# A change to a kernel

A Trainium2 kernel in Tile. Each change is traced through the code before it is run; then its result is given, and at the end why.

## The inputs

From the reference program:

~~~python
kernel_name = 'mk_sandwich_d1_jaxref_r4_c457a6'
~~~

The reference program's inputs, by name, type and shape:

~~~text
L0_attn_x: float32 [1, 4096, 256]
L0_attn_w_attn: float32 [768, 256]
L0_attn_b_attn: float32 [768]
L0_attn_la_attn: float32 [32, 256]
L0_attn_lb_attn: float32 [768, 32]
L0_attn_w_proj: float32 [256, 256]
L0_attn_b_proj: float32 [256]
L0_attn_la_proj: float32 [32, 256]
L0_attn_lb_proj: float32 [256, 32]
L0_ffn_qweights: int32 [6, 256, 256]
L0_ffn_scales: float32 [6, 256, 16]
L0_ffn_biases: float32 [6, 256]
L0_ffn_lora_a: float32 [6, 32, 256]
L0_ffn_lora_b: float32 [6, 256, 32]
L0_ffn_ln_gamma: float32 [3, 256]
L0_ffn_ln_beta: float32 [3, 256]
~~~

## The kernel

This version passes the check below.

~~~python
from contextlib import ExitStack
from itertools import chain
import concourse.bass as bass
import concourse.tile as tile
from concourse import mybir
from concourse._compat import with_exitstack
from concourse.bass import ds, ts
from concourse.masks import make_identity
F32 = mybir.dt.float32
I32 = mybir.dt.int32
F32R = mybir.dt.float32r
AF = mybir.ActivationFunctionType
ALU = mybir.AluOpType
AX = mybir.AxisListType
PSUM = bass.MemoryType.PSUM
DRAM = bass.MemoryType.DRAM
P = 128
NEG = -3.0e38
EPS = 1e-5
LEAD = 5
@with_exitstack
def tile_layer(
    ctx: ExitStack,
    tc: tile.TileContext,
    x: bass.AP,
    w_attn_t: bass.AP,
    b_attn: bass.AP,
    la_attn: bass.AP,
    lb_attn_t: bass.AP,
    w_proj_t: bass.AP,
    b_proj: bass.AP,
    la_proj: bass.AP,
    lb_proj_t: bass.AP,
    qweights: bass.AP,
    scales: bass.AP,
    biases: bass.AP,
    lora_a: bass.AP,
    lora_b_t: bass.AP,
    ln_gamma: bass.AP,
    ln_beta: bass.AP,
    out: bass.AP,
):
    nc = tc.nc
    T, C = x.shape
    H, HD, R = 16, 16, 32
    G = H // 4
    CH = 512
    NT = CH // P
    NCH = T // CH
    NC = C // P
    NB = ln_gamma.shape[0]
    GS = C // scales.shape[2]
    VW = HD + 1
    LORA_SCALE = 0.5
    SM_SCALE = 1.0 / 4.0
    const = ctx.enter_context(tc.tile_pool(name="const", bufs=1))
    small = ctx.enter_context(tc.tile_pool(name="small", bufs=3))
    dram = ctx.enter_context(tc.tile_pool(name="dram", bufs=1, space=DRAM))
    first = ctx.enter_context(ExitStack())
    kv = first.enter_context(tc.tile_pool(name="kv", bufs=1))
    work = first.enter_context(tc.tile_pool(name="work", bufs=2))
    stacks = first.enter_context(tc.tile_pool(name="stacks", bufs=2))
    ps_sc = first.enter_context(tc.tile_pool(name="ps_sc", bufs=3, space=PSUM))
    ps_av = first.enter_context(tc.tile_pool(name="ps_av", bufs=1, space=PSUM))
    ps_m = first.enter_context(tc.tile_pool(name="ps_m", bufs=1, space=PSUM))
    def misc():
        return ps_m.tile([P, 512], F32, tag="misc", name="misc")
    def stage(shape, dtype=F32):
        return work.tile(shape, dtype, tag="p", name="stage", bufs=4)
    ident = const.tile([P, P], F32, name="ident")
    make_identity(nc, ident)
    mask = const.tile([P, 1, P], F32, name="mask")
    nc.gpsimd.memset(mask, 0.0)
    nc.gpsimd.affine_select(
        out=mask[:, 0, :],
        in_=mask[:, 0, :],
        pattern=[[-1, P]],
        compare_op=ALU.is_ge,
        fill=NEG,
        base=0,
        channel_multiplier=1,
    )
    neg_half = const.tile([P, NT], F32, name="neg_half")
    nc.gpsimd.memset(neg_half, -0.5)
    maxima = [const.tile([P, NT, 2, HD * 4], F32, name=f"maxima{i}") for i in range(2)]
    for t in maxima:
        nc.gpsimd.memset(t, 0.0)
    ones = const.tile([P, 2, P], F32R, name="ones")
    xs = {}
    def load_x(ch):
        xs[ch] = work.tile([P, NT, C], F32, tag="x", name="x_sb", bufs=2)
        nc.sync.dma_start(xs[ch], x[ts(ch, CH), :].rearrange("(t p) c -> p t c", p=P))
    load_x(0)
    la_a = work.tile([R, 2, C], F32, tag="y", name="la_a", bufs=2)
    nc.scalar.dma_start(la_a[:, 0, :], la_attn)
    nc.scalar.dma_start(la_a[:, 1, :], la_proj)
    nc.vector.tensor_scalar(la_a, la_a, LORA_SCALE, None, ALU.mult)
    lb_a = work.tile([R, 4 * C], F32, tag="tok", name="lb_a", bufs=2)
    nc.scalar.dma_start(lb_a[:, 0 : 3 * C], lb_attn_t)
    nc.scalar.dma_start(lb_a[:, 3 * C :], lb_proj_t)
    w_qkv = const.tile([P, NC, 3 * C], F32, name="w_qkv")
    w_p = const.tile([P, NC, C], F32, name="w_p")
    for i in range(4):
        raw = stage([P, NC, C])
        src = w_proj_t if i == 3 else w_attn_t[:, ts(i, C)]
        nc.scalar.dma_start(raw, src.rearrange("(c p) o -> p c o", p=P))
        for c in range(NC):
            ps = misc()[:, :C]
            nc.tensor.matmul(
                ps,
                lhsT=la_a[:, i // 3, ts(c, P)],
                rhs=lb_a[:, ts(i, C)],
                start=True,
                stop=True,
            )
            dst = w_p[:, c, :] if i == 3 else w_qkv[:, c, ts(i, C)]
            nc.vector.tensor_tensor(dst, ps, raw[:, c, :], ALU.add)
    b_rows = work.tile([8, P], F32, tag="o", name="b_rows", bufs=2)
    nc.gpsimd.memset(b_rows, 0.0)
    nc.scalar.dma_start(b_rows[0:4, :], b_attn[0 : 2 * C].rearrange("(i p) -> i p", p=P))
    b_qk = const.tile([P, 4], F32, name="b_qk")
    ps = misc()
    nc.tensor.transpose(ps[:, :4], b_rows[0:4, :], ident[:4, :4])
    nc.vector.tensor_copy(b_qk, ps[:, :4])
    where = const.tile([P, 2], F32, name="where")
    picks = ident.rearrange("p (i q) -> p i q", i=2)
    for p in range(2):
        nc.vector.tensor_reduce(
            where[:, p : p + 1], picks[:, :, ds(2 * p, 2)], AX.XY, ALU.add
        )
    nc.vector.tensor_copy(ones, where.rearrange("p (a b) -> p a b", b=1).to_broadcast([P, 2, P]))
    b_v = const.tile([P, C], F32, name="b_v")
    nc.scalar.dma_start(b_v, b_attn[ds(2 * C, C)].partition_broadcast(P))
    b_p = const.tile([P, 1, C], F32, name="b_p")
    nc.scalar.dma_start(b_p[:, 0, :], b_proj.partition_broadcast(P))
    b_f1 = const.tile([P, NB, C], F32, name="b_f1")
    for b in range(NB):
        nc.scalar.dma_start(b_f1[:, b, :], biases[2 * b].partition_broadcast(P))
    f_rows = work.tile([3 * NB, C], F32, tag="xnT", name="f_rows", bufs=2)
    nc.scalar.dma_start(f_rows[0:NB, :], ln_gamma)
    nc.scalar.dma_start(f_rows[NB : 2 * NB, :], ln_beta)
    for b in range(NB):
        nc.scalar.dma_start(f_rows[2 * NB + b : 2 * NB + b + 1, :], biases[2 * b + 1 : 2 * b + 2, :])
    f_vecs = const.tile([P, NC, 3 * NB], F32, name="f_vecs")
    ps = misc()
    for c in range(NC):
        nc.tensor.transpose(
            ps[:, ts(c, 3 * NB)], f_rows[:, ts(c, P)], ident[: 3 * NB, : 3 * NB]
        )
    nc.vector.tensor_copy(f_vecs.rearrange("p c n -> p (c n)"), ps[:, : NC * 3 * NB])
    w_f = [const.tile([P, NC, C], F32, name=f"w_f{i}") for i in range(2 * NB)]
    def ffn_weight(i):
        raw = stage([P, NC, C], I32)
        nc.sync.dma_start(raw, qweights[i].rearrange("(c p) d -> p c d", p=P))
        sc = small.tile([P, NC * C // GS, 1], F32, tag="sc", name="sc", bufs=2)
        for c in range(NC):
            n = C // GS
            nc.sync.dma_start(sc[:, ts(c, n), 0], scales[i, ts(c, P), :])
        lab = work.tile([R, 2, C], F32, tag="y", name="lab", bufs=2)
        nc.sync.dma_start(lab[:, 0, :], lora_a[i])
        nc.sync.dma_start(lab[:, 1, :], lora_b_t[i])
        w = stage([P, NC * C // GS, GS])
        nc.gpsimd.tensor_scalar(
            w.rearrange("p g e -> p (g e)"),
            raw.rearrange("p c d -> p (c d)"),
            1.0 / 7.5,
            -1.0,
            ALU.mult,
            ALU.add,
        )
        nc.gpsimd.tensor_tensor(w, w, sc.to_broadcast([P, NC * C // GS, GS]), ALU.mult)
        wv = w.rearrange("p (c g) e -> p c (g e)", c=NC)
        yield
        for c in range(NC):
            ps = misc()[:, :C]
            nc.tensor.matmul(
                ps, lhsT=lab[:, 0, ts(c, P)], rhs=lab[:, 1, :], start=True, stop=False
            )
            for o in range(NC):
                nc.tensor.matmul(
                    ps[:, ts(o, P)],
                    lhsT=wv[:, o, ts(c, P)],
                    rhs=ident,
                    start=False,
                    stop=o == NC - 1,
                )
            nc.scalar.copy(w_f[i][:, c, :], ps)
            yield
    def row_stats(src):
        st = small.tile([P, NT, 6], F32, tag="st", name="st")
        mv = small.tile([P, NT, 2], F32, tag="mv", name="mv")
        for t in range(NT):
            nc.vector.bn_stats(st[:, t, :], src[:, t, :])
            nc.vector.bn_aggr(mv[:, t, :], st[:, t, :])
        rstd = small.tile([P, NT], F32, tag="rstd", name="rstd")
        nc.vector.tensor_scalar(rstd, mv[:, :, 1], EPS, None, ALU.add)
        nc.gpsimd.tensor_tensor(rstd, rstd, neg_half, ALU.pow)
        return mv, rstd
    def normalize(dst, src, mv, rstd):
        for t in range(NT):
            nc.vector.tensor_scalar(
                dst[:, t, :],
                src[:, t, :],
                mv[:, t, 0:1],
                rstd[:, t : t + 1],
                ALU.subtract,
                ALU.mult,
            )
    def to_features(src, c):
        ps = misc()
        for t in range(NT):
            nc.tensor.transpose(ps[:, ts(t, P)], src[:, t, ts(c, P)], ident)
        return ps
    def tok():
        return work.tile([P, NT, C], F32, tag="tok", name="tok", bufs=2)
    vs, ys = {}, {}
    kds, qds, qss, kss = {}, {}, {}, {}
    def project(xnT, i, dst):
        for f in range(NC):
            halves = [
                work.tile([P, CH], F32R, tag=f"half{n}", name=f"half{n}", bufs=2) for n in range(2)
            ]
            ps = misc()
            for c in range(NC):
                nc.tensor.matmul(
                    ps,
                    lhsT=w_qkv[:, c, ds(i * C + f * P, P)],
                    rhs=xnT[:, c, :],
                    start=c == 0,
                    stop=c == NC - 1,
                )
            bias = b_qk[:, 2 * i + f : 2 * i + f + 1]
            nc.scalar.activation(halves[0], ps, AF.Identity, bias=bias, scale=1.0)
            nc.vector.scalar_tensor_tensor(
                halves[1],
                ps,
                bias,
                halves[0].bitcast(F32),
                ALU.add,
                ALU.subtract,
            )
            rows = dst.rearrange("(h r d) t -> h d r t", r=4, d=HD)
            for h in range(P // HD):
                to = rows[f * P // HD + h]
                for n in range(2):
                    half = halves[n].bitcast(F32)[ts(h, HD), :].rearrange("d (r t) -> d r t", r=1)
                    nc.sync.dma_start(
                        (to[:, n::2, :] if i else to[:, ts(n, 2), :]).bitcast(F32),
                        half.to_broadcast([HD, 2, CH]),
                    )
            yield
    def fetch(tag, src, g, bufs):
        t = stacks.tile([P, 2, CH], F32R, tag=tag, name=tag, bufs=bufs)
        nc.sync.dma_start(
            t.bitcast(F32), src.rearrange("(g p r) t -> g r p t", g=G, p=2)[g].bitcast(F32)
        )
        return t
    def prep(ch):
        if ch not in xs:
            load_x(ch)
        mv, rstd = row_stats(xs[ch])
        yield
        xn = tok()
        normalize(xn, xs[ch], mv, rstd)
        yield
        xnT = work.tile([P, NC, CH], F32, tag="xnT", name="xnT", bufs=2)
        for c in range(NC):
            nc.scalar.copy(xnT[:, c, :], to_features(xn, c))
            yield
        qds[ch] = dram.tile([4 * C, CH], F32R, tag="qd", name="qd", bufs=2)
        kds[ch] = dram.tile([4 * C, CH], F32R, name=f"kd{ch}")
        vs[ch] = kv.tile([P, NT, H * VW + HD], F32, name=f"v{ch}")
        yield from project(xnT, 0, qds[ch])
        yield from project(xnT, 1, kds[ch])
        v = vs[ch]
        heads = v[:, :, : H * VW].rearrange("p t (h e) -> p t h e", e=VW)
        nc.gpsimd.memset(heads[:, :, :, HD : HD + 1], 1.0)
        nc.gpsimd.memset(v[:, :, H * VW :], 0.0)
        for t0 in range(0, NT, 2):
            ps = misc().rearrange("p (t o) -> p t o", t=2)
            for i in range(2):
                for c in range(NC):
                    nc.tensor.matmul(
                        ps[:, i, :],
                        lhsT=xnT[:, c, ts(t0 + i, P)],
                        rhs=w_qkv[:, c, 2 * C :],
                        start=c == 0,
                        stop=c == NC - 1,
                    )
            for i in range(2):
                nc.vector.tensor_tensor(
                    heads[:, t0 + i, :, 0:HD],
                    ps[:, i, :].rearrange("p (h d) -> p h d", d=HD),
                    b_v.rearrange("p (h d) -> p h d", d=HD),
                    ALU.add,
                )
            yield
    mss = {}
    def maxima_of(ch, g):
        qs = qss[ch, g] = fetch("qs", qds[ch], g, 3)
        ks = kss[ch, g] = {}
        parts = small.tile([P, NT, 4, NCH], F32, tag="parts", name="parts", bufs=2)
        for kc in [ch, *range(ch)]:
            ks[kc] = fetch("ks", kds[kc], g, 12)
            for t in range(NT):
                w = CH if kc < ch else (t + 1) * P
                for pair in range(2):
                    ps = ps_sc.tile([P, 2, 512], F32, tag="sc", name="sc_max")
                    for i in range(2):
                        rows = ds(64 * i, 64)
                        nc.tensor.matmul(
                            ps[:, i, :w],
                            lhsT=qs[rows, pair, ts(t, P)],
                            rhs=ks[kc][rows, pair, :w],
                            start=True,
                            stop=True,
                        )
                    if kc == ch:
                        nc.vector.tensor_tensor(
                            ps[:, :, ts(t, P)],
                            ps[:, :, ts(t, P)],
                            mask.to_broadcast([P, 2, P]),
                            ALU.add,
                        )
                    nc.vector.tensor_reduce(
                        parts[:, t, 2 * pair : 2 * pair + 2, kc], ps[:, :, :w], AX.X, ALU.max
                    )
                    if (kc, t, pair) != (max(ch - 1, 0), NT - 1, 1):
                        yield
        top = small.tile([P, NT, 4], F32, tag="top", name="top", bufs=2)
        nc.vector.tensor_reduce(
            top.rearrange("p t j -> p (t j)"),
            parts.rearrange("p t j k -> p (t j) k")[:, :, : ch + 1],
            AX.X,
            ALU.max,
            negate=True,
        )
        high = small.tile([P, NT, 4], F32R, tag="high", name="high", bufs=2)
        nc.vector.tensor_copy(high, top)
        m = maxima[(ch * G + g) % 2]
        for pair in range(2):
            for n in range(2):
                dst = m[:, :, :, 2 * pair + n]
                a = top[:, :, ds(2 * pair, 2)]
                h = high.bitcast(F32)[:, :, ds(2 * pair, 2)]
                if n == 0:
                    nc.vector.tensor_copy(dst, h)
                else:
                    nc.vector.tensor_tensor(dst, a, h, ALU.subtract)
        yield
    def spread_maxima(ch, g):
        m = maxima[(ch * G + g) % 2]
        ps = misc()
        for t in range(NT):
            nc.tensor.transpose(
                ps[:, ts(t, P)], m[:, t, :, :].rearrange("p i e -> p (i e)"), ident
            )
        ms = work.tile([P, CH], F32R, tag="ms", name="ms", bufs=2)
        nc.vector.tensor_copy(ms, ps)
        mss[ch, g] = ms
    avs, outs, yds = {}, {}, {}
    def key_tiles(ch):
        return [*range(NT * ch, NT * (ch + 1)), *range(NT * ch)]
    def first_query(ch, kt):
        return max(0, kt - NT * ch) * P
    def scores(ch, g, kt, pair):
        qs, ks, ms = qss[ch, g], kss[ch, g], mss[ch, g]
        c0 = first_query(ch, kt)
        ps = ps_sc.tile([P, 2, 512], F32, tag="sc", name="sc_exp")
        for i in range(2):
            rows = ds(64 * i, 64)
            nc.tensor.matmul(
                ps[:, i, c0:],
                lhsT=ks[kt // NT][rows, pair, ts(kt % NT, P)],
                rhs=qs[rows, pair, c0:],
                start=True,
                stop=False,
            )
        for i in range(2):
            rows = ds(64 * i, 64)
            nc.tensor.matmul(
                ps[:, i, c0:],
                lhsT=ones[rows, pair, :],
                rhs=ms[rows, c0:],
                start=False,
                stop=True,
            )
        pr = work.tile([P, 2, CH], F32, tag="p", name="probs", bufs=4)
        nc.scalar.activation(pr[:, :, c0:], ps[:, :, c0:], AF.Exp, scale=SM_SCALE)
        if kt >= NT * ch:
            nc.gpsimd.affine_select(
                out=pr[:, :, ds(c0, P)],
                in_=pr[:, :, ds(c0, P)],
                pattern=[[0, 2], [1, P]],
                compare_op=ALU.is_ge,
                fill=0.0,
                base=0,
                channel_multiplier=-1,
            )
        return pr
    def values(ch, g, kt, probs, a=0, b=2):
        order = key_tiles(ch)
        if kt == order[0]:
            avs[ch, g] = ps_av.tile([P, CH], F32, tag="av", name="av")
        av = avs[ch, g]
        c0 = first_query(ch, kt)
        lo, hi = (c0 + i * (CH - c0) // 2 for i in (a, b))
        for j in range(4):
            nc.tensor.matmul(
                av[ts(j, 32), lo:hi],
                lhsT=vs[kt // NT][:, kt % NT, ds((4 * g + j) * VW, 32)],
                rhs=probs[j // 2][:, j % 2, lo:hi],
                start=kt == order[0],
                stop=kt == order[-1],
            )
        if kt == order[-1] and b == 2:
            o = outs[ch, g] = work.tile([P, CH], F32, tag="o", name="o", bufs=2)
            nc.scalar.copy(o, avs.pop((ch, g)))
    def finish(ch, g):
        o = outs.pop((ch, g))
        ps = misc()
        for t in range(NT):
            nc.tensor.transpose(ps[:, ts(t, P)], o[:, ts(t, P)], ident)
        rows = ps.rearrange("p (t j e) -> p t j e", t=NT, e=32)
        rden = small.tile([P, NT, 4, 1], F32, tag="rden", name="rden", bufs=2)
        nc.vector.reciprocal(rden, rows[:, :, :, HD : HD + 1])
        if g == 0:
            ys[ch] = work.tile([P, NT, C], F32, tag="y", name="y", bufs=2)
        nc.vector.tensor_tensor(
            ys[ch][:, :, ts(g, 4 * HD)].rearrange("p t (j d) -> p t j d", d=HD),
            rows[:, :, :, 0:HD],
            rden.to_broadcast([P, NT, 4, HD]),
            ALU.mult,
        )
        if g == G - 1:
            yds[ch] = dram.tile([P, NT, C], F32, name=f"yd{ch}")
            nc.sync.dma_start(yds[ch], ys.pop(ch))
    def tail(ch, work, psum):
        def banks():
            return psum.tile([P, 2, 512], F32, tag="ps", name="ps")
        def tok(name):
            return work.tile([P, NT, C], F32, tag=name, name=name)
        def features(name, src):
            ps = banks()
            for c in range(NC):
                for t in range(NT):
                    nc.tensor.transpose(ps[:, c, ts(t, P)], src[:, t, ts(c, P)], ident)
            return ps
        def linear(srcT, w):
            ps = banks().rearrange("p b (t o) -> p (b t) o", t=2)
            for t in range(NT):
                for c in range(NC):
                    nc.tensor.matmul(
                        ps[:, t, :],
                        lhsT=srcT[:, c, ts(t, P)],
                        rhs=w[:, c, :],
                        start=c == 0,
                        stop=c == NC - 1,
                    )
            return ps
        def fm():
            return work.tile([P, NC, CH], F32, tag="fm", name="fm")
        y = tok("y")
        nc.sync.dma_start(y, yds[ch])
        xt = tok("xt")
        nc.sync.dma_start(xt, x[ts(ch, CH), :].rearrange("(t p) c -> p t c", p=P))
        yT = fm()
        nc.scalar.copy(yT, features("yT", y))
        yield
        a = tok("u")
        nc.vector.tensor_tensor(a, linear(yT, w_p), b_p.to_broadcast([P, NT, C]), ALU.add)
        normalize(a, a, *row_stats(a))
        nc.gpsimd.tensor_tensor(xt, xt, a, ALU.add)
        yield
        h = tok("y")
        normalize(h, xt, *row_stats(xt))
        hT = work.tile([P, NC, CH], F32, tag="hT", name="hT")
        nc.scalar.copy(hT, features("hT", h))
        yield
        for b in range(NB):
            u = tok("u")
            nc.vector.tensor_tensor(
                u,
                linear(hT, w_f[2 * b]),
                b_f1[:, b : b + 1, :].to_broadcast([P, NT, C]),
                ALU.add,
            )
            normalize(u, u, *row_stats(u))
            yield
            gT = fm()
            ps = features("uT", u)
            for c in range(NC):
                nc.scalar.activation(
                    gT[:, c, :],
                    ps[:, c, :],
                    AF.Gelu,
                    bias=f_vecs[:, c, NB + b : NB + b + 1],
                    scale=f_vecs[:, c, b : b + 1],
                )
            yield
            ps = banks()
            for o in range(NC):
                for c in range(NC):
                    nc.tensor.matmul(
                        ps[:, o, :],
                        lhsT=w_f[2 * b + 1][:, c, ts(o, P)],
                        rhs=gT[:, c, :],
                        start=c == 0,
                        stop=c == NC - 1,
                    )
            for o in range(NC):
                nc.vector.scalar_tensor_tensor(
                    hT[:, o, :],
                    ps[:, o, :],
                    f_vecs[:, o, 2 * NB + b : 2 * NB + b + 1],
                    hT[:, o, :],
                    ALU.add,
                    ALU.add,
                )
            yield
        z = tok("u")
        ps = banks().rearrange("p b (t c) -> p (b t) c", t=2)
        for t in range(NT):
            for c in range(NC):
                nc.tensor.transpose(ps[:, t, ts(c, P)], hT[:, c, ts(t, P)], ident)
        nc.scalar.copy(z, ps)
        normalize(z, z, *row_stats(z))
        nc.gpsimd.tensor_tensor(z, z, xt, ALU.add)
        nc.sync.dma_start(out[ts(ch, CH), :].rearrange("(t p) c -> p t c", p=P), z)
    def run(steps):
        for _ in steps:
            pass
    run(prep(0))
    groups = [(ch, g) for ch in range(NCH) for g in range(G)]
    begin = [0]
    for ch, _ in groups:
        begin.append(begin[-1] + 2 * NT * (ch + 1))
    dues = []
    for n, (ch, g) in enumerate(groups):
        since, until = (max(0, begin[i] - LEAD) if i >= 0 else 0 for i in (n - 1, n))
        steps = 2 * NT * (ch + 1)
        dues += [since + i * (until - since) // steps for i in range(steps)]
    stream = chain.from_iterable(maxima_of(*group) for group in groups)
    with tc.manual_schedule(engines={mybir.EngineType.PE}):
        made = 0
        def maxima_until(half):
            nonlocal made
            while made < len(dues) and dues[made] <= half:
                next(stream)
                made += 1
        for _ in range(2 * NT):
            next(stream)
            made += 1
        spread_maxima(0, 0)
        waiting = None
        for n, (ch, g) in enumerate(groups):
            nk = NT * (ch + 1)
            if g == 0:
                others, due, done = iter(()), 0, 0
                if ch + 1 < NCH:
                    others = prep(ch + 1)
                    due = 11
                if 1 <= ch <= 2 * NB:
                    others = chain(others, ffn_weight(ch - 1))
                    due += 3
                turns = G * nk - nk - LEAD
            for i, kt in enumerate(key_tiles(ch)):
                half = begin[n] + 2 * i
                now = due * min(g * nk + i + 1, turns) // turns - done
                done += now
                whole = now or waiting is None or i < 2 or waiting[2] in range(NT * ch, nk)
                probs = [scores(ch, g, kt, 0)]
                if whole and i:
                    probs.append(scores(ch, g, kt, 1))
                maxima_until(half)
                if waiting:
                    values(*waiting, 0, 2 if whole else 1)
                if i == 2 and n:
                    finish(*groups[n - 1])
                if len(probs) < 2:
                    probs.append(scores(ch, g, kt, 1))
                maxima_until(half + 1)
                if not whole:
                    values(*waiting, 1, 2)
                for _ in range(now):
                    next(others, None)
                if i == nk - 2 and n + 1 < len(groups):
                    spread_maxima(*groups[n + 1])
                waiting = (ch, g, kt, probs)
        values(*waiting)
        finish(*groups[-1])
    first.close()
    wide = 4
    work = ctx.enter_context(tc.tile_pool(name="wide", bufs=wide))
    psum = ctx.enter_context(tc.tile_pool(name="ps", bufs=4, space=PSUM))
    with tc.manual_schedule(engines={mybir.EngineType.PE}):
        queue = [tail(ch, work, psum) for ch in range(NCH)]
        active, turn = [], 0
        while queue or active:
            if queue and len(active) < wide and turn % 4 == 0:
                active.append(queue.pop(0))
            turn += 1
            for steps in list(active):
                if next(steps, "end") == "end":
                    active.remove(steps)
_SHAPE = (1, 4096, 256)
def kernel(**inputs):
    import concourse.bacc as bacc
    import numpy as np
    from concourse.bass_utils import run_bass_kernel_spmd
    a = {k.split("_", 2)[2]: np.asarray(v) for k, v in inputs.items()}
    given = {
        "x": a["x"].reshape(_SHAPE[1:]),
        "w_attn_t": a["w_attn"].T,
        "b_attn": a["b_attn"],
        "la_attn": a["la_attn"],
        "lb_attn_t": a["lb_attn"].T,
        "w_proj_t": a["w_proj"].T,
        "b_proj": a["b_proj"],
        "la_proj": a["la_proj"],
        "lb_proj_t": a["lb_proj"].T,
        "qweights": a["qweights"],
        "scales": a["scales"],
        "biases": a["biases"],
        "lora_a": a["lora_a"],
        "lora_b_t": a["lora_b"].transpose(0, 2, 1),
        "ln_gamma": a["ln_gamma"],
        "ln_beta": a["ln_beta"],
    }
    nc = bacc.Bacc("TRN2", target_bir_lowering=False, num_devices=1)
    arrays, args = {}, []
    for name, v in given.items():
        v = np.ascontiguousarray(v)
        arrays[f"in_{name}_dram"] = v
        args.append(
            nc.dram_tensor(
                f"in_{name}_dram", v.shape, mybir.dt.from_np(v.dtype), kind="ExternalInput"
            ).ap()
        )
    args.append(nc.dram_tensor("out_dram", _SHAPE[1:], F32, kind="ExternalOutput").ap())
    with tile.TileContext(nc) as tc:
        tile_layer(tc, *args)
    r = run_bass_kernel_spmd(nc, [arrays], core_ids=[0])
    return r.results[0]["out_dram"].reshape(_SHAPE)
~~~

## The check

Each version is built for the chip and then run in the instruction-level simulator with its race detector on. The run must end, and the outputs must be finite and agree with the reference within bounds. A version can fail by a data race, a semaphore race, a deadlock, NaN or inf, wrong values, a read of memory that it has not written, or a refusal by the build. The simulator fills memory that was never written with NaN and refuses most reads of bytes that still belong to an earlier tile. Tile gives a tile its slot at its first write; tiles of one tag take their slots in the order in which the code first writes them, while other ready work may be reordered; a deadlock over slots is found when the kernel is built. The race detector takes semaphore waits and drains, with what follows from them, as order. Queue order serves between TensorE's matmuls and transposes, except in the row-tile case below; on another engine it does not order a compute instruction's write after an earlier compute instruction's read, whatever the distance. It also counts as data races, when nothing orders them, two engines on one PSUM bank and 32-partition quadrant, reads included; two matmuls from different row tiles of one tiling mode into one bank and quadrant; and two Pool instructions in which different Q7 cores both read or both write the same 16 partitions, the cores being counted from each operand's start partition. A wait on an engine's compute instruction covers its earlier compute instructions. Most reads of SBUF or PSUM bytes last written under another tensor's name are refused, padding included.

## Change 1, to the kernel above

~~~diff
--- before.py
+++ after.py
@@ -66,7 +66,7 @@
     def misc():
         return ps_m.tile([P, 512], F32, tag="misc", name="misc")
     def stage(shape, dtype=F32):
-        return work.tile(shape, dtype, tag="p", name="stage", bufs=4)
+        return work.tile(shape, dtype, tag="p", name="stage", bufs=6)
     ident = const.tile([P, P], F32, name="ident")
     make_identity(nc, ident)
     mask = const.tile([P, 1, P], F32, name="mask")
@@ -385,7 +385,7 @@
                 start=False,
                 stop=True,
             )
-        pr = work.tile([P, 2, CH], F32, tag="p", name="probs", bufs=4)
+        pr = work.tile([P, 2, CH], F32, tag="p", name="probs", bufs=6)
         nc.scalar.activation(pr[:, :, c0:], ps[:, :, c0:], AF.Exp, scale=SM_SCALE)
         if kt >= NT * ch:
             nc.gpsimd.affine_select(
@@ -398,13 +398,11 @@
                 channel_multiplier=-1,
             )
         return pr
-    def values(ch, g, kt, probs, a=0, b=2):
+    def values(ch, g, kt, probs, lo, hi):
         order = key_tiles(ch)
         if kt == order[0]:
             avs[ch, g] = ps_av.tile([P, CH], F32, tag="av", name="av")
         av = avs[ch, g]
-        c0 = first_query(ch, kt)
-        lo, hi = (c0 + i * (CH - c0) // 2 for i in (a, b))
         for j in range(4):
             nc.tensor.matmul(
                 av[ts(j, 32), lo:hi],
@@ -413,7 +411,7 @@
                 start=kt == order[0],
                 stop=kt == order[-1],
             )
-        if kt == order[-1] and b == 2:
+        if kt == order[-1] and hi == CH:
             o = outs[ch, g] = work.tile([P, CH], F32, tag="o", name="o", bufs=2)
             nc.scalar.copy(o, avs.pop((ch, g)))
     def finish(ch, g):
@@ -542,17 +540,52 @@
         dues += [since + i * (until - since) // steps for i in range(steps)]
     stream = chain.from_iterable(maxima_of(*group) for group in groups)
     with tc.manual_schedule(engines={mybir.EngineType.PE}):
-        made = 0
+        made, fills, run = 0, 0, 0
+        jobs, small_steps, others, pending = [], [], iter(()), 0
+        def next_values(columns):
+            while jobs and columns > 0 and jobs[0][0] <= fills:
+                _, ch, g, kt, probs, lo = jobs.pop(0)
+                hi = CH if kt == NT * ch else min(CH, lo + columns)
+                values(ch, g, kt, probs, lo, hi)
+                columns -= hi - lo
+                if hi < CH:
+                    jobs.insert(0, (0, ch, g, kt, probs, hi))
+                elif kt == key_tiles(ch)[-1]:
+                    small_steps.append((fills + 4, finish, (ch, g)))
+        def used():
+            nonlocal fills, run, pending
+            fills += 1
+            run += 1
+            if run < 3:
+                return
+            run = 0
+            behind = sum(CH - job[-1] for job in jobs)
+            done = True
+            if pending > 0:
+                next(others, None)
+                pending -= 1
+            elif small_steps and small_steps[0][0] <= fills:
+                _, step, group = small_steps.pop(0)
+                step(*group)
+            else:
+                done = False
+            if not done or behind > 3 * CH // 2:
+                next_values(384 if behind <= 3 * CH // 2 else 512)
         def maxima_until(half):
             nonlocal made
             while made < len(dues) and dues[made] <= half:
                 next(stream)
                 made += 1
+                if made in ends:
+                    small_steps.append((fills + 4, spread_maxima, groups[ends[made]]))
+                used()
+        ends = {}
+        for n, (ch, _) in enumerate(groups):
+            ends[sum(2 * NT * (c + 1) for c, _ in groups[: n + 1])] = n
         for _ in range(2 * NT):
             next(stream)
             made += 1
         spread_maxima(0, 0)
-        waiting = None
         for n, (ch, g) in enumerate(groups):
             nk = NT * (ch + 1)
             if g == 0:
@@ -564,31 +597,29 @@
                     others = chain(others, ffn_weight(ch - 1))
                     due += 3
                 turns = G * nk - nk - LEAD
+            for late in [job for job in small_steps if job[2] == (ch, g)]:
+                small_steps.remove(late)
+                late[1](*late[2])
             for i, kt in enumerate(key_tiles(ch)):
-                half = begin[n] + 2 * i
                 now = due * min(g * nk + i + 1, turns) // turns - done
                 done += now
-                whole = now or waiting is None or i < 2 or waiting[2] in range(NT * ch, nk)
-                probs = [scores(ch, g, kt, 0)]
-                if whole and i:
-                    probs.append(scores(ch, g, kt, 1))
-                maxima_until(half)
-                if waiting:
-                    values(*waiting, 0, 2 if whole else 1)
-                if i == 2 and n:
-                    finish(*groups[n - 1])
-                if len(probs) < 2:
-                    probs.append(scores(ch, g, kt, 1))
-                maxima_until(half + 1)
-                if not whole:
-                    values(*waiting, 1, 2)
-                for _ in range(now):
+                pending += now
+                probs = []
+                for pair in range(2):
+                    probs.append(scores(ch, g, kt, pair))
+                    if pair:
+                        jobs.append((fills + 3, ch, g, kt, probs, first_query(ch, kt)))
+                    used()
+                    maxima_until(begin[n] + 2 * i + pair)
+            if g == G - 2 and pending:
+                for _ in range(pending):
                     next(others, None)
-                if i == nk - 2 and n + 1 < len(groups):
-                    spread_maxima(*groups[n + 1])
-                waiting = (ch, g, kt, probs)
-        values(*waiting)
-        finish(*groups[-1])
+                pending = 0
+        while jobs:
+            fills += 3
+            next_values(CH)
+        for _, step, group in small_steps:
+            step(*group)
     first.close()
     wide = 4
     work = ctx.enter_context(tc.tile_pool(name="wide", bufs=wide))
~~~

### Trace

1. The hunks in order:
   - `stage` and `probs`: tag `p` in `work` goes from 4 to 6 slots of 4096 B.
   - `values` takes `lo, hi` directly. The `o` copy now fires on `hi == CH`.
   - New `jobs`, `small_steps`, `pending`, `fills`, `run`, with `next_values` and `used`. Values matmuls, prep steps, `finish` and `spread_maxima` are now issued only on every third fill of PSUM tag `sc`.
   - `ends` maps a count in `made` to the group whose maxima are complete.
   - The main loop loses `waiting` and `whole`. It flushes late steps at a group's start and `pending` at the end of `g == G - 2`. A drain loop follows.

2. Does SBUF still fit? Bytes per partition, with NB taken as 3, the largest value that `ffn_weight(ch - 1)` with ch ≤ 7 can serve:
   - const is about 31.9 kB and kv is 8×4608 = 36864.
   - work is x 8192, y 8192, tok 8192, p 24576, o 4096, xnT 8192, halves 8192, ms 4096, in all 73728.
   - stacks is 15×4096 = 61440, and small is about 2 kB (`sc` is small).
   - The sum is about 206000 against the about 208 KiB the Trainium skill's SBUF page gives as usable. It fits, by more than 5 KiB.

3. Names. `run` becomes an integer after `run(prep(0))` has been called, and `tail` does not call it. `used` declares it nonlocal. `ends[8] = 0` is never looked up in `maxima_until`, and `spread_maxima(0, 0)` stays explicit. Nothing breaks here.

4. Are the PSUM flags right with variable column splits? The group's first tile has `kt == NT * ch`, so `hi = CH` and `start` covers all 512 columns of each quadrant. Later tiles accumulate with `start=False`, in FIFO order. `avs` is created once, because the first job is never split. For `start`, this closes on `hi = CH if kt == NT * ch`.

5. Next is the slot rule. PE order is the code's order under `manual_schedule(engines={mybir.EngineType.PE})`. Tag `sc` has 3 slots, so the fill three after a score tile needs that tile's exp done. The exp writes a `p` tile and needs one of 6 slots. A `p` slot comes free only after all values matmuls of its job. Does the new pacing always issue values before PE needs the blocked `sc` slot? The loop has to be run.

6. Dues with LEAD 5: group 1 gets 0,0,0,1,1,1,2,2; group 2 gets 3..10; group 3 gets 11..18; group 4 starts at 19. For ch 0, `turns = 7` and `due = 11`, so `now` is 1,2,1,2,1,2,2. The first eight maxima are not counted in `fills`.

7. Group 0, S being a score fill and M a maxima fill:
   - kt0: S f1, M f2, f3 (prep step 1), f4, S f5 (job kt0, ready 7). M f6 has nothing pending, but ready 7 > 6, so no values. M f7, f8.
   - kt1: S f9 (prep 2). M f10, f11. Job kt1 has lo 128. S f12 runs prep 3; behind = 512+384 = 896 > 768, so `next_values(512)` finishes kt0. M f13.
   - kt2: S f14, M f15 (prep 4, behind 384, no values), S f16 (job lo 256), M f17.
   - kt3: S f18 (prep 5, behind 640, none), M f19, S f20 (job lo 384), M f21 (prep 6; behind = 384+256+128 = 768, and `behind > 3 * CH // 2` is false, so none).

   Three jobs remain: kt1, kt2, kt3. All six `p` slots are live.

8. Group 1, kt0. The late `spread_maxima(0, 1)` runs. S f22 has its exp waiting on a slot of kt1. M f23, S f24. At f24 prep 7 runs; behind = 768+512 = 1280, so `next_values(512)` takes kt1 whole (384) and kt2 columns 256..384 (128). M f25 reuses f22's `sc` slot, whose exp is now unblocked by kt1's values earlier in PE order. This trip closes.

9. Group 1, kt1, with `pending` raised by 2:
   - Live `p` tiles: kt2 (two, columns 384..512 unread), kt3 (two), and group 1's kt0 (two). Six in all, so S f26's exp has no slot until kt2's remainder is issued.
   - M f27 is the third fill. `pending > 0`, so prep 8 runs and `done` is true. Behind = 128+128+512 = 768, again not above 768, so no values are issued.
   - S f28, run 1.
   - M f29, from `maxima_until(11)` (due 11), run 2, so `used` returns early.

   The `sc` fills f26, f27, f28 fill the three slots, so f29's matmul needs f26's slot. That needs f26's exp, which needs kt2's `p` tile released. That release needs the values matmuls for kt2's columns 384..512, which come no earlier than the action at f30, after f29 in the pinned PE order. PE waits for ACT, and ACT waits for a later PE instruction: a cycle.

10. Could some other free `p` slot serve? The initial `stage` tiles are long consumed, and `ffn_weight` starts only at ch 1, so the live tiles are exactly those six. There is no seventh.

11. The other end, independently. In the last group no maxima are due (all before `begin[31] - 5`), so only score fills drive `used`. Three fills produce 768 columns for full tiles, while `next_values` takes at most 512. Over 28 full tiles the backlog grows well past three jobs, ahead of the `while jobs` drain. The same cycle returns there.

12. Do the delayed prep steps cause an earlier build error? `maxima_of(1, 0)` starts at due 19 and needs `qds[1]` and the first half of K, prep steps 5 and 7. Those were issued by f24, well before half 19. No missing key and no unwritten DRAM read there.

13. Weighing: arithmetic and memory ownership hold on the lines read. The slot cycle at f26–f29 depends only on the code's PE order and on 6 and 3 slots, so it holds on every schedule, and it recurs in the last group. The forecast is a deadlock, found when the kernel is built.

Verdict before the run: it deadlocks (chance of passing: 4 in 100).

### Result

The version deadlocked.

~~~text
DeadlockException: Deadlock detected!
Tile probs_18695 (needed by I-18696, InstActivation from kernel.py::389) is waiting for a slot of tag 'p' of pool 'work' (bufs=6); all of that tag's slots are held by probs_18637, probs_18649, probs_18657, probs_18665, probs_18679, probs_18687.
Tile sc_exp_18716 (needed by I-18717, InstMatmult from kernel.py::372) is waiting for a slot of tag 'sc' of pool 'ps_sc' (bufs=3); all of that tag's slots are held by sc_exp_18690, sc_exp_18702, sc_exp_18709.
If the tiles on a line above must be live at the same time, raise bufs= for their tag or give some of them another tag.
  line 672, in kernel: with tile.TileContext(nc) as tc:
~~~

## Why change 1 failed

Another version passed the same check. Against the failing version:

~~~diff
--- before.py
+++ after.py
@@ -409,7 +409,7 @@
                 lhsT=vs[kt // NT][:, kt % NT, ds((4 * g + j) * VW, 32)],
                 rhs=probs[j // 2][:, j % 2, lo:hi],
                 start=kt == order[0],
-                stop=kt == order[-1],
+                stop=kt == order[-1] and hi == CH,
             )
         if kt == order[-1] and hi == CH:
             o = outs[ch, g] = work.tile([P, CH], F32, tag="o", name="o", bufs=2)
@@ -569,8 +569,9 @@
                 step(*group)
             else:
                 done = False
-            if not done or behind > 3 * CH // 2:
-                next_values(384 if behind <= 3 * CH // 2 else 512)
+            late = behind > 3 * CH // 2 or len(jobs) > 2
+            if not done or late:
+                next_values(CH if late else 3 * CH // 4)
         def maxima_until(half):
             nonlocal made
             while made < len(dues) and dues[made] <= half:
@@ -605,6 +606,8 @@
                 done += now
                 pending += now
                 probs = []
+                while len(jobs) > 2:
+                    next_values(CH)
                 for pair in range(2):
                     probs.append(scores(ch, g, kt, pair))
                     if pair:
~~~

The cycle is between tags `p` and `sc`, in a stretch with only score fills. All tiles the message names on `sc` are `sc_exp`, so no maxima tile is involved. No maxima are due in the last group, so it likely stands there. The ids fit this reading: `kt0`'s values come after the fill of `sc_exp_18690`, and the six held `probs` are `kt1`, `kt2` and `kt3` of that group.

`used` acts once in three fills (`if run < 3: return`). Three score fills make 1.5 jobs, up to 768 columns, while one action's budget is at most 512. At that action behind is 512+384+256+128 = 1280, and `next_values` takes just `kt0`. Three jobs of two `probs` tiles stay live, filling all six slots. `probs_18695` waits for a slot, `sc_exp_18690`, `sc_exp_18702` and `sc_exp_18709` wait for their exps, and `sc_exp_18716` cannot start. The next values come after it in the pinned PE order.

`while len(jobs) > 2: next_values(CH)` before the scores cures it: two jobs hold four slots, leaving two for the new pair. `len(jobs) > 2` in `late` counts slots rather than columns and helps; alone it would not change this 512-column action. The deciding rule comes from the code and the message.

On a chip. The build stops while the instructions are being ordered, so no program exists and nothing reaches a chip.

The trace in hindsight. The forecast was right, but its first cause was wrong: step 11 decided the case, not step 9. Step 5, "the fill three after a score tile needs that tile's exp done", is false: a slot comes from whichever is free. Step 8, "M f25 reuses f22's `sc` slot", and step 9, "f29's matmul needs f26's slot", follow from it; f23's and f27's slots fall free after `tensor_reduce`. The action at f30 then issues 768 columns: 128, 128 and all 512 of group 1's `kt0`, which `hi = CH if kt == NT * ch` never splits. Step 13, the cycle at f26–f29 "holds on every schedule", is false: the build got past it. Step 11's 768 against 512 holds, though the stop comes before the 28 full tiles build up a backlog. The passing version lacks that fault.

To carry over. When consumers in a pinned engine order are paced by a column count, count instead the live tiles per slot tag over the stretch with the fewest other fills, and let a free slot of any finished tile be reused before calling a cycle.
